# A change to a kernel

A Trainium2 kernel in Tile for eight cores. Each change is traced through the code before it is run; then its result is given, and at the end why.

## The inputs

The reference program's inputs, by name, type and shape, before any split over the cores:

~~~text
x: bfloat16 [4, 384, 64, 64]
L0_conv_ln_w: bfloat16 [384]
L0_conv_ln_b: bfloat16 [384]
L0_conv_in_proj_w: bfloat16 [1536, 384]
L0_conv_conv_w: bfloat16 [768, 1, 4]
L0_conv_conv_b: bfloat16 [768]
L0_conv_x_proj_w: bfloat16 [56, 768]
L0_conv_dt_w: bfloat16 [768, 24]
L0_conv_dt_b: bfloat16 [768]
L0_conv_A_log: bfloat16 [768, 16]
L0_conv_D: bfloat16 [768]
L0_conv_out_proj_w: bfloat16 [384, 768]
L1_conv_w_qkv: bfloat16 [1152, 384]
L1_conv_b_qkv: bfloat16 [1152]
L1_conv_w_proj: bfloat16 [384, 384]
L1_conv_b_proj: bfloat16 [384]
L1_conv_rel_bias: bfloat16 [12, 7, 7]
~~~

## The kernel

This version passes the check below. Parts that the changes do not touch are left out, as marked.

~~~python
from concourse import mybir
import concourse.bass as bass
from concourse.kernels.custom_comms.operand import DstId, remote_transfer
from concourse.libnrt import (
    TRN2_NUM_CORES_PER_NODE as NODE,
    PhysicalAddress,
    get_dma_mask_from_physical,
    logical_to_physical_core_id,
)
from concourse.masks import make_identity
BF = mybir.dt.bfloat16
F32 = mybir.dt.float32
# ... lines 13 to 15 left out
T = 512
# ... lines 17 to 38 left out
def kernel(tc, ins, outs):
    nc = tc.nc
    out = outs[0]
    V, S, G, PE = nc.vector, nc.scalar, nc.gpsimd, nc.tensor
# ... lines 43 to 87 left out
    v_dram = nc.dram_tensor("v_dram", [2660, 12 * 33], BF)
    with tc.sbuf_pool(name="const", bufs=1) as cp, tc.sbuf_pool(name="big", bufs=1) as bigp:
# ... lines 90 to 152 left out
        with tc.sbuf_pool(name="prep", bufs=1) as wp, tc.psum_pool(name="prepps", bufs=2) as pp:
# ... lines 154 to 170 left out
            def raw(name, shape, src, eng):
                t = wp.tile(shape, BF, name=name)
                eng.dma_start(out=t[:], in_=src)
                return t
            def vec3(name, src, eng, n=3):
                return raw(name + "_bf", [128, n], src.rearrange("(t p) -> p t", p=128), eng)
# ... lines 177 to 312 left out
        ):
# ... lines 314 to 437 left out
            def f_conv(k, i, m0=0, m1=4):
# ... lines 439 to 441 left out
                for kk in range(m0, m1):
                    PE.matmul(ps[:], lhsT=cwd[:, i, kk, :], rhs=st[k]["xb"][:, i, kk : kk + T], start=(kk == 0), stop=(kk == 3))
# ... lines 444 to 588 left out
            def f_pox(k):
                pt = p1.tile([128, 3, T], BF, tag="pt", name="pt")
                st[k]["pt"] = pt
                swap(pt[:], st[k]["own"][:])
            def f_resp(k, c):
# ... lines 594 to 598 left out
                PE.matmul(ps[:], lhsT=ident[:], rhs=d["pt"][:, c, :], start=False, stop=True)
# ... lines 600 to 631 left out
            def e_hc(j, m, eng):
# ... lines 633 to 637 left out
                eng.tensor_tensor(out=h[:, sl, :], in0=h[:, sl, :], in1=st[k]["Cb", n // 4][:, sl, :], op=ALU.mult)
# ... lines 639 to 649 left out
            def unit(f, p, i, a, m):
                at(a, f, p, i, 0, m)
                at(a + 1, f, p, i, m, 4)
# ... lines 653 to 659 left out
            def place_pre1(b0, p):
# ... lines 661 to 665 left out
                for i in range(3):
                    unit(f_inp, p, i, b0 + 16 + 2 * i, 2)
                    at(b0 + 18 + 2 * i, f_xb, p, i)
                    unit(f_inp, p, 3 + i, b0 + 22 + 2 * i, 2)
                    at(b0 + 24 + 2 * i, f_zr, p, i)
                at(b0 + 31, f_zsv, p)
                for i in range(3):
                    unit(f_conv, p, i, b0 + (29, 31, 32)[i], (2, 3, 2)[i])
# ... lines 674 to 715 left out
            for i in range(3):
                unit(f_conv, 1, i, 5 + 2 * i, 2)
# ... lines 718 to 723 left out
            for i in range(3):
                unit(f_inp, 0, 3 + i, 13 + 2 * i, 2)
                at(15 + 2 * i, f_zv, 0, i)
                unit(f_inp, 1, 3 + i, 19 + 2 * i, 2)
# ... lines 728 to 823 left out
            with tc.manual_schedule():
# ... lines 825 to 961 left out
                for c in range(3):
                    PE.matmul(rp[c], lhsT=ident[:], rhs=d["pt"][:, c, :], start=False, stop=True)
# ... lines 964 to 969 left out
        with (
# ... lines 971 to 974 left out
            tc.psum_pool(name="pT", bufs=1) as pT,
            tc.psum_pool(name="pO", bufs=1) as pO,
            tc.psum_pool(name="pM", bufs=2) as pM,
        ):
# ... lines 979 to 1037 left out
            def bank(spare, name):
                if isinstance(spare, tuple):
                    return spare[0].tile([128, 512], F32, tag=spare[1], name=name)
                return pS.tile([128, 512], F32, tag="S", name=name) if spare else pM.tile([128, 512], F32, tag="m", name=name)
            def v_blk(i, spare=False):
                m = min(128, 2660 - i * 128)
                ps = bank(spare, "psV")
                for k in range(3):
                    PE.matmul(ps[0:m, 0:384], lhsT=xpf[:, k, i * 128 : i * 128 + m], rhs=wqs[:, k, 768:1152],
                              start=(k == 0), stop=(k == 2))
                yield
                t = vts[i % len(vts)]
                S.copy(out=t[0:m, :, 0:32], in_=ps[0:m, 0:384].rearrange("p (h c) -> p h c", c=32))
                nc.sync.dma_start(out=v_dram[i * 128 : i * 128 + m, :], in_=t[0:m].rearrange("p h c -> p (h c)"))
            def q_blk(bi, i, spare=False):
                r0, QR, QC = bands[bi]
                nt = 32 // QC
                if i == 0:
                    ctx["Q", bi] = a2.tile([128, 3, nt, 2, 64], BF, tag="Q", name="Q")
                ps = bank(spare, "psQ")
                for k in range(3):
                    PE.matmul(ps[:, 0 : QR * 64], lhsT=wqs[:, k, i * 128 : (i + 1) * 128],
                              rhs=xp[:, k, 3 + r0 : 3 + r0 + QR, 3:67], start=(k == 0), stop=(k == 2))
                yield
                pv = ps[:, 0 : QR * 64].rearrange("p (a c s b) -> p a c s b", c=nt, s=2, b=QC)
                for ab in range(2):
                    o = ctx["Q", bi][:, i, :, ab, :].rearrange("p c (a b) -> p a c b", b=QC)
                    V.tensor_scalar(out=o, in0=pv[:, :, :, ab, :], scalar1=SC, scalar2=bq[:, i : i + 1], op0=ALU.mult,
                                    op1=ALU.add)
            def k_blk(i, k0, nk, spare=False, eng=None):
                ps = bank(spare, "psK")
                for k in range(3):
                    PE.matmul(ps[:, 0 : nk * 70], lhsT=wqs[:, k, 384 + i * 128 : 384 + (i + 1) * 128],
                              rhs=xp[:, k, k0 : k0 + nk, :], start=(k == 0), stop=(k == 2))
                yield
                o, src = K[:, i, k0 : k0 + nk, :], ps[:, 0 : nk * 70].rearrange("p (a b) -> p a b", b=70)
                (eng or S.copy)(out=o, in_=src)
            def v_win(bi, t):
                r0, QR, QC = bands[bi]
                KR, KC = (QR + 6) // 2, QC + 6
                Vw = a3.tile([128, 2, 2, 12, 33], BF, tag="Vw", name="Vw")
                ctx["Vw", bi, t] = Vw
                for ab in range(2):
                    for j in range(2):
                        off = ((r0 + KR * j) * 70 + t * 2 * QC + QC * ab) * VE
                        src = bass.AP(tensor=vflat.tensor, offset=vflat.offset + off,
                                      ap=[[70 * VE, KR], [VE, KC], [1, VE]])
                        nc.sync.dma_start(out=Vw[0 : KR * KC, ab, j].rearrange("p h c -> p (h c)"), in_=src)
# ... lines 1086 to 1100 left out
            def stage_e(u):
                bi, t, g = groups[u]
                r0, QR, QC = bands[bi]
                ks = (QR + 6) * (QC + 6)
                bmt = bm[0 if QR == 8 else 1]
                P = a3.tile([128, 4, ks], BF, tag="P", name="P")
                sn = a2.tile([128, 4, ks], F32, tag="sn", name="sn")
                nm = a3.tile([128, 4], F32, tag="nm", name="nm")
                ctx["P", u] = P
                for hh, ps in enumerate(ctx.pop(("S", u))):
                    V.tensor_tensor_reduce(out=sn[:, hh, :], in0=ps[:], in1=bmt[:, g * 4 + hh, :], scale=-1.0,
                                           scalar=3.0e38, op0=ALU.add, op1=ALU.min, accum_out=nm[:, hh : hh + 1])
                    S.activation(out=P[:, hh, :], in_=sn[:, hh, :], func=AF.Exp, scale=-1.0, bias=nm[:, hh : hh + 1])
            def stage_t(u):
# ... lines 1115 to 1118 left out
                pt_ps = pT.tile([128, 4, 2, 128], BF, tag="pt", name="pt_ps")
# ... lines 1120 to 1122 left out
                ctx["pt", u] = pt_ps
            def stage_c(u):
# ... lines 1125 to 1129 left out
                V.tensor_copy(PTt[0:kh], ctx.pop(("pt", u))[0:kh])
            def stage_v(u):
# ... lines 1132 to 1136 left out
                if g == 0:
                    ctx["O"] = pO.tile([128, 12, 33], F32, tag="O", name="O")
                O = ctx["O"]
                for hh in range(4):
                    hd = g * 4 + hh
                    for j in range(2):
                        for ab in range(2):
                            PE.matmul(O[64 * ab : 64 * ab + 64, hd, :], lhsT=PTt[0:kh, hh, j, 64 * ab : 64 * ab + 64],
                                      rhs=Vw[0:kh, ab, j, hd, :], start=(j == 0), stop=(j == 1))
            def norm(bi, t):
                O = ctx.pop("O")
                ri = a2.tile([128, 12], F32, tag="ri", name="ri")
                V.reciprocal(ri[:], O[:, :, 32])
                On = a2.tile([128, 384], BF, tag="On", name="On")
                V.tensor_tensor(out=On[:].rearrange("p (h c) -> p h c", c=32), in0=O[:, :, 0:32],
# ... lines 1152 to 1210 left out
                                rows = out[b0:4, 128 * sl.start : 128 * sl.stop].rearrange("t p (h a) b -> p h t a b", h=2)
                                nc.sync.dma_start(
                                    out=rows[:, h, :, r0 : r0 + QR, :].rearrange("p t a b -> p t (a b)"),
                                    in_=ev[:, 2 * b0 + h : 8 : 2, sl.start],
                                )
                    elif arm.logical % 8 == 0:
                        for b in bs:
                            rows = out[b].rearrange("(t p) (h a) b -> p h t a b", p=128, h=2)
                            for h in range(2):
                                nc.sync.dma_start(
                                    out=rows[:, h, :, r0 : r0 + QR, :].rearrange("p t a b -> p t (a b)"),
                                    in_=ev[:, 2 * b + h],
                                )
            def new_rows(bi):
                r0, QR, QC = bands[bi]
                return (0, QR + 6) if bi == 0 else (r0 + 6, QR)
            def v_range(bi):
                k0, nk = new_rows(bi)
                return range(0 if bi == 0 else (k0 * 70 + 127) // 128, min(21, ((k0 + nk) * 70 + 127) // 128))
            NU = len(groups)
            early, units = {}, {}
            pend = []
            def flush(n):
                while len(pend) > n:
                    for _ in pend.pop(0):
                        pass
            def flush_act():
                late = [g for g in pend if g.__name__ == "q_blk"]
                for g in [g for g in pend if g.__name__ != "q_blk"]:
                    for _ in g:
                        pass
                pend[:] = late
            def unit(gen, room=1):
                flush(room)
                next(gen)
                pend.append(gen)
            load = {}
            def place(u, f, *args, w):
                units.setdefault(u, []).append((f, args))
                load[u] = load.get(u, 0) + w
            for bi in range(len(bands)):
                nt = 32 // bands[bi][2]
                u0 = first[bi]
                for t in range(nt):
                    w = first[bi, t] + 2
                    early.setdefault(w + 3, []).append((norm, (bi, t)))
                    place(w + 3, o_tr, bi, t, w=400)
                    if (bi, t) != (0, 0):
                        early.setdefault(first[bi, t] - 3, []).append((v_win, (bi, t)))
                end = u0 + 3 * nt
                for c in range(3):
                    place(end + 3 + (c if bands[bi][1] == 8 else 0), proj, bi, c, w=(3 if bi < len(bands) - 1 else 4) * 64 * bands[bi][1])
                if bi < 2:
                    for b, d in enumerate((8, 10, 11, 13)):
                        early.setdefault(end + d, []).append((store, (bi, (b,))))
                else:
                    early.setdefault(end + (8 if bi == 2 else 6), []).append((store, (bi,)))
            queue = []
            for bi in range(1, len(bands)):
                u0, u1 = first[bi - 1], first[bi]
                k0, nk = new_rows(bi)
                queue += [(1, u1 - 5, 1152, v_blk, (i,)) for i in v_range(bi)]
                queue += [(1, u1 - 2, 840, k_blk, (i, r, 4)) for i in range(3) for r in range(k0, k0 + nk, 4)]
                queue += [(max(u0, 1), u1 - 2, 192 * bands[bi][1], q_blk, (bi, i)) for i in range(3)]
            end = first[len(bands) - 1] - 1
            mean = (sum(n[2] for n in queue) + sum(load.get(u, 0) for u in range(end))) / end
            for u in range(end):
                while queue:
                    ready = [n for n in queue if n[0] <= u]
                    due = [n for n in queue if n[1] <= u]
                    behind = sum(load.get(v, 0) for v in range(u + 1)) - mean * (u + 1)
                    if due:
                        n = due[0]
                    elif ready and behind + ready[0][2] / 2 <= 0 and load.get(u, 0) < 1.5 * mean:
                        n = ready[0]
                    else:
                        break
                    queue.remove(n)
                    place(u, n[3], *n[4], w=n[2])
            with tc.manual_schedule(engines={mybir.EngineType.PE, mybir.EngineType.DVE, mybir.EngineType.Activation, mybir.EngineType.SP}):
# ... lines 1291 to 1315 stand in the diff
                    for f, args in early.get(u, ()):
                        f(*args)
                    if 1 < u < NU:
                        stage_e(u)
                    flush(0)
                    if u == 4:
                        psp = p_bias(bvb)
                    elif u == 5:
                        V.tensor_tensor(out=bp[:], in0=psp[:, 0:3], in1=bproj[:], op=ALU.add)
                    if 0 <= u - 1 < NU:
                        stage_t(u - 1)
                        stage_c(u - 1)
                    if 0 <= u - 2 < NU:
                        stage_v(u - 2)
                    here = units.get(u, ())
                    for f, args in here[:1]:
                        unit(f(*args))
                    if 0 < u < NU - 1:
                        stage_s(u + 1)
                    for f, args in here[1:]:
                        unit(f(*args))
                    if not here and u < NU - 1 or u == NU + 1:
                        ps = pM.tile([128, 512], F32, tag="m", name="warm_ps")
                        for _ in range(2):
                            PE.matmul(ps[:], lhsT=ident[:], rhs=wqs[:, 0, 0:512], start=True, stop=True)
class _Tagged:
    def __init__(self, pool, tag):
        self.pool, self.tag = pool, tag
    def tile(self, shape, dtype, tag=None, name=None):
        return self.pool.tile(shape, dtype, tag=self.tag, name=name)
~~~

## The check

Each version is built for the chip and then run in the instruction-level simulator with its race detector on. The run must end, and the outputs must be finite and agree with the reference within bounds. A version can fail by a data race, a semaphore race, a deadlock, NaN or inf, wrong values, a read of memory that it has not written, or a refusal by the build. The simulator fills memory that was never written with NaN and refuses most reads of bytes that still belong to an earlier tile. Tile gives a tile its slot at its first write; tiles of one tag take their slots in the order in which the code first writes them, while other ready work may be reordered; a deadlock over slots is found when the kernel is built. The race detector takes semaphore waits and drains, with what follows from them, as order. Queue order serves between TensorE's matmuls and transposes, except in the row-tile case below; on another engine it does not order a compute instruction's write after an earlier compute instruction's read, whatever the distance. It also counts as data races, when nothing orders them, two engines on one PSUM bank and 32-partition quadrant, reads included; two matmuls from different row tiles of one tiling mode into one bank and quadrant; and two Pool instructions in which different Q7 cores both read or both write the same 16 partitions, the cores being counted from each operand's start partition. A wait on an engine's compute instruction covers its earlier compute instructions. Most reads of SBUF or PSUM bytes last written under another tensor's name are refused, padding included.

## Change 1, to the kernel above

~~~diff
--- before.py
+++ after.py
@@ -1291,25 +1291,35 @@
                 bvb = q_bias()
                 x_rows(XE, 38)
                 vs = list(v_range(0))
-                for i in vs:
-                    unit(v_blk(i, True), 3)
-                def kk(i, spare):
-                    unit(k_blk(i, 0, 7, spare, V.tensor_copy))
-                    unit(k_blk(i, 7, 7, spare, V.tensor_copy if i == 0 else None))
-                kk(0, True)
-                unit(q_blk(0, 0, True))
-                v_win(0, 0)
-                kk(1, False)
+                def kb(i, j, bank=True, eng=None):
+                    unit(k_blk(i, 7 * j, 7, bank, eng), 2)
+                def vb(n, spare=True):
+                    for i in vs[:n]:
+                        unit(v_blk(i, spare), 2)
+                    del vs[:n]
+                vb(2)
+                kb(0, 0, True, V.tensor_copy)
+                kb(0, 1, True, V.tensor_copy)
+                unit(q_blk(0, 0, True), 2)
+                vb(2, False)
                 flush(0)
                 stage_s(0)
-                unit(q_blk(0, 1))
+                kb(1, 0, (pT, "pt"), V.tensor_copy)
+                vb(1, False)
+                kb(1, 1, (pO, "O"), V.tensor_copy)
+                vb(1, False)
+                flush(0)
                 stage_e(0)
-                unit(k_blk(2, 0, 7, (pT, "pt")))
-                unit(k_blk(2, 7, 7, (pO, "O")))
+                unit(q_blk(0, 1), 1)
+                vb(len(vs), False)
                 flush(0)
+                v_win(0, 0)
                 stage_s(1)
+                kb(2, 0, (pT, "pt"))
+                kb(2, 1, (pO, "O"))
+                flush(0)
+                stage_e(1)
                 unit(q_blk(0, 2))
-                stage_e(1)
                 flush(0)
                 for u in range(max(max(early), max(units)) + 2):
                     flush_act()
~~~

### Trace

1. The hunk, in order.
 - The `v_blk` loop over `vs` with room 3 goes. `kk` becomes `kb(i, j, bank, eng)` with room 2, and `vb(n, spare)` emits the first `n` entries of `vs` and deletes them.
 - Prologue before `stage_s(0)`: two v blocks, both K halves of i=0 and q(0,0) in tag "S", then two v blocks in tag "m".
 - Between `stage_s(0)` and `stage_e(0)`: K of i=1 in (pT,"pt") and (pO,"O") with `V.tensor_copy`, plus two v blocks in "m".
 - Then q(0,1) and the remaining v blocks in "m", `flush(0)`, and the moved `v_win(0, 0)`.
 - Then `stage_s(1)`, K of i=2 in pT and pO, `flush(0)`, `stage_e(1)`, and last q(0,2).

2. Are all v blocks emitted exactly once? The K halves are rows 0-6 and 7-13, so band 0 has QR + 6 = 14 rows. `v_range(0)` is then range(0, min(21, (980+127)//128)) = range(0, 8), eight blocks. `vb` takes 2, 2, 1, 1, and `len(vs)`, which is 2 at that point. The argument is evaluated before the call, and `vs[:n]` is a copy, so `del vs[:n]` after the loop disturbs nothing. Slice deletion does not rebind `vs`, so it stays a closure name. Blocks 0-7 are each emitted once.

3. First trips, by hand. The "S" tag's buffer count is left out; pT and pO take one bank each and pM two, which leaves at most four of the eight banks.
 - v0 writes S tile 1, v1 tile 2; pend = [v0, v1].
 - K(0,0): `flush(2)` does nothing; tile 3; pend has three entries.
 - K(0,1): `flush(2)` pops v0, so its `S.copy` and store are issued; tile 4.
 - q(0,0): v1 is popped; tile 5 takes v0's slot, whose copy is already issued.
 - v2: K(0,0) popped, "m" tile 1. v3: K(0,1) popped, "m" tile 2.
 - `flush(0)` drains q(0,0), v2, v3.

 With four S slots each new S tile waits only on an eviction already in its engine's stream. The removed code kept four such blocks open at once (`unit(v_blk(i, True), 3)`), and here at most three S tiles are open.

4. Does `stage_s(0)` have its operands? Its body is left out; group 0 has heads 0-3, which are 128 channels, i=0. `ctx["Q", 0]` is created in q(0,0), and both halves of `K[:, 0]` are evicted by `kb(0, ...)`, all drained by the end of the `flush(0)` before it. `stage_e(0)` pops `ctx["S", 0]` later, after the call that fills it. Operands are in place.

5. Middle trips, after `stage_s(0)`.
 - K(1,0): pT; pend 1. v4: "m" tile 3, whose slot v2's copy has released; pend 2.
 - K(1,1): pO; pend 3. v5: `flush(2)` pops K(1,0), a DVE copy; "m" tile 4. `flush(0)` drains v4, K(1,1), v5.

 Are the borrowed banks legal? [128, 512] F32 is 2 KiB, one bank; "pt" as [128,4,2,128] BF is also 2 KiB per partition, and "O" is 1584 bytes in a bank-padded slot. DVE reading PSUM and writing bf16 to SBUF is allowed by the PSUM page of the Trainium skill; the narrow-write rule concerns PSUM outputs only. Only columns 0-489 written by the matmuls are read. Legal.

6. Last prologue trips, and a real suspicion: `unit(q_blk(0, 1), 1)` takes an "m" slot, v6 takes the other under room 2, and v7 finds pend = [q1, v6], so `flush(2)` evicts nothing. v7 writes a third "m" tile while pM has `bufs=2`. Can it deadlock?
 - v7's first matmul on PE waits for the release of q1's or v6's bank.
 - The release of q1's bank needs q1's `V.tensor_scalar`, written later, at `flush(0)`.
 - DVE's stream before that op holds the K(1,·) copies and `stage_e(0)`'s reduces, which depend on PE work issued before q1.
 - q1's eviction itself needs only q1's matmuls, ahead of v6 and v7 on PE, and `bq`.
 - v6's and v7's copies are on ACT, after `stage_e(0)`'s `Exp`, and nothing on DVE ahead of the eviction needs them.

 So PE stalls on one of these evictions, and DVE does not wait on v7. The wait graph is acyclic. `manual_schedule(engines=...)` names engines; an order of each engine's own stream admits this, though the builder's handling is not printed. No cycle is shown by the printed code.

7. Does `stage_e(0)` late in the order harm the S slots? `stage_s(1)` needs S slots again; `stage_e(0)`, whose DVE reads release them, is written earlier. The number of S tiles before `stage_s(0)` goes from 11 to 5, so heads rotate onto other slots. Reuse of a slot goes through a DVE read wait, and that read waited for the earlier matmul, so two row tiles do not meet in one bank unordered. No PSUM conflict.

8. `v_win(0, 0)` moved past the `flush(0)` that follows `vb(len(vs), False)`. Its window spans rows 0-13 at 70 columns, elements below row 980, and the eight blocks cover rows 0-1023, all stored before it in code. It had been called after every v store before the change too. Here a DRAM read follows DRAM writes on the same queue; the DMA page says two DMAs on one queue are unordered without a semaphore wait, so Tile's tracking of `v_dram` must supply it, exactly the dependency type it tracks between accesses. The consumer is `stage_v(0)` at u = 2, written later; `v_win(0, 1)` falls at u = 0, so `Vw` tiles keep their order.

9. Is `vts` reused safely? Blocks still come in rising order, and `vts[i % len(vts)]` is rewritten by `S.copy` after an earlier store reads it; that is a tracked write-after-read. ACT waits for a store whose copy precedes it on ACT, so no loop arises.

10. `stage_s(1)` needs Q and K of i=1: q(0,1) drains at the `flush(0)` before it and K(1,·) at an earlier one. K(2,0) and K(2,1) reuse pT and pO after the DVE copies of K(1,·), and their `S.copy` calls come at `flush(0)` ahead of `stage_e(1)`. q(0,2) takes the next "m" slot and drains before the loop. `stage_s(2)` runs at u = 1, and `stage_e(2)` at u = 2 under `1 < u`. `stage_t(0)` at u = 1 and `stage_v(0)` at u = 2 take pT and pO after the K(2,·) copies. All three groups are served.

11. New names: `kb` and `vb` are local helpers. Whether left-out code uses either name cannot be seen, so nothing is claimed there. `kk` has no remaining printed use as that helper; in `f_conv` it is a loop variable.

12. Weighing. No missing operand, uncovered row or cyclic wait was found. The riskiest new access is v7's matmul into a third "m" tile, closed by the next `flush(0)`, whose `V.tensor_scalar` for q1 needs nothing that v7 produces. The moved `v_win` is closed by `vb(len(vs), False)` and the `flush(0)` before it. The forecast is a pass, with the slot wait in step 6 as the main residual doubt.

Verdict before the run: it passes the check (chance of passing: 80 in 100).

### Result

The version passed the check.

## Why change 1 passed

A near version produced NaN or inf:

~~~text
concourse.bass_interp.WorkerFailure: Worker process crashed during simulation: 1 (exit code 1), 2 (exit code 1), 3 (exit code 1), 4 (exit code 1), 5 (exit code 1), 6 (exit code 1), 7 (exit code 1), 8 (exit code 1)
Worker 1 raised bass_rust.NonfiniteError: v_dram has 16632 nan elements, 42.857142857142854%
(The other workers' errors are in this exception's `raised`, and on stderr.)
~~~

From that version to this one:

~~~diff
--- before.py
+++ after.py
@@ -1313,6 +1313,6 @@
                 unit(q_blk(0, 1), 1)
                 vb(len(vs), False)
+                flush(0)
                 v_win(0, 0)
-                flush(0)
                 stage_s(1)
                 kb(2, 0, (pT, "pt"))
~~~

The weakest place is the moved `v_win(0, 0)`, which reads `v_dram` rows that the v blocks must have stored. `vb(len(vs), False)` only opens the last two blocks. `unit` with room 2 leaves pend as q(0,1), v6, v7, because `flush(2)` pops only above two entries and finds one and then two on those calls. Their `S.copy` and `nc.sync.dma_start` to `v_dram` therefore come only at the following `flush(0)`.

In this version that `flush(0)` precedes `v_win(0, 0)`; in the near version it follows, so the read is written ahead of the two stores and Tile has no earlier write to order it after.

The message fits by count. With QR = 8 and QC = 8, one window is KR = 7 by KC = 14, 98 rows of 396 elements, 38808 in all. 16632 of them is 42 rows, three of the seven window rows: 42.857%. For j = 1 the window rows are 7 to 13. Rows 11 and 12 begin at 770 and 840, in block 6 (768 to 895), and row 13 at 910, in block 7 (from 896). Rows 7 to 10 lie in blocks already stored. The message does not say which window it was; one with j = 1 is likely.

The deciding rule comes from the code: `yield` defers a block's store until a flush.

On a chip. No chip run of this version is shown, and a pass in the simulator leaves that open.

The trace in hindsight. The forecast was right, and step 8 decided it: all eight blocks are "stored before it in code", through the `flush(0)` that the near version puts after `v_win(0, 0)`. Step 12 names that closing line too, though it ranks v7's third "m" tile higher. The result settles the slot doubt of step 6: the build found no deadlock with q(0,1), v6 and v7 open on two "m" buffers.

No step's conclusion is proven false, but two sentences are inexact. Step 7 says that "Reuse of a slot goes through a DVE read wait", yet v0 and v1 leave their "S" slots by `S.copy`, a ScalarE read; that read is waited for in the same way. Step 10 has K(1,·) drain at an earlier `flush(0)`, yet K(1,0) is popped by v5's `flush(2)`, as step 5 says. The recounts hold: eight blocks, 11 to 5 "S" tiles, pend of three.

Step 3 assumes the "S" buffer count, step 7 the left-out body of `stage_s`, step 8 the left-out `first` in "`v_win(0, 1)` falls at u = 0", and step 9 the left-out `vts`.

To carry over. When blocks emit their stores only after a `yield` and a read of the stored buffer is moved, count what is still pending at the read and check that every block whose store it needs has been flushed before it, not merely that the call that opened the last block stands there.
